# A change to a kernel

A Trainium2 kernel in Tile for eight cores. Each change is traced through the code before it is run; then its result is given, and at the end why.

## The inputs

From the reference program:

~~~python
kernel_name = 'mk_conv_preact_d2_conv_nhwc1024_r4_c8eeff'
~~~

The reference program's inputs, by name, type and shape, before any split over the cores:

~~~text
x: bfloat16 [32, 16, 16, 256]
L0_conv_Wq: bfloat16 [256, 256]
L0_conv_Wk: bfloat16 [256, 256]
L0_conv_Wv: bfloat16 [256, 256]
L0_conv_bv: bfloat16 [256]
L0_conv_Wo: bfloat16 [256, 256]
L0_conv_bo: bfloat16 [256]
L0_conv_logit_scale: bfloat16 [16, 1, 1]
L0_conv_cpb_w1: bfloat16 [128, 2]
L0_conv_cpb_b1: bfloat16 [128]
L0_conv_cpb_w2: bfloat16 [16, 128]
L1_conv_w_qkv0: bfloat16 [256, 768]
L1_conv_w_out0: bfloat16 [256, 256]
L1_conv_w_qkv1: bfloat16 [256, 768]
L1_conv_w_out1: bfloat16 [256, 256]
~~~

## The kernel

This version passes the check below.

~~~python
import math
from contextlib import ExitStack
import numpy as np
import ml_dtypes
from concourse.kernels.custom_comms.operand import get_peer_info
from concourse.libnrt import ArmIdentity
from concourse import mybir
import concourse.bass as bass
F32 = mybir.dt.float32
BF = mybir.dt.bfloat16
AF = mybir.ActivationFunctionType
ALU = mybir.AluOpType
NI = 4
SKEW = 3
P2P = (2, 3)
NODE = 128
PAS = {a.logical: a.pa for a in (ArmIdentity(i, n=NODE) for i in range(NODE))}
SAFE = 4.0
def input_shard_spec():
    return {"x": (("core_a", "core_b", "hbm"), None, None, None)}
def _consts():
    p = np.arange(128)
    cols = {}
    parts = []
    n = 0
    def add(name, a):
        nonlocal n
        full = np.zeros((128, a.shape[1]), np.float32)
        full[: a.shape[0]] = a
        cols[name] = (n, a.shape[1])
        n += a.shape[1]
        parts.append(full)
    q = np.arange(128)
    w, r, c = q // 64, (q // 8) % 8, q % 8
    src = r * 16 + (8 * w + c + 4) % 16
    P1 = np.zeros((128, 128))
    P1[src, q] = 1
    add("P1", P1)
    add("ident", np.eye(128))
    add("P2", P1.T)
    ss = np.zeros((128, 2, 32))
    for ch in range(2):
        for j in range(32):
            ss[:, ch, j] = (j % 16) == ch * 8 + p // 16
    add("ss", ss.reshape(128, 64))
    bd = ((p[:, None] % 32) // 16 == np.arange(32)[None, :] // 16) / 16.0
    add("bd", bd)
    vm = np.zeros((128, 2, 256))
    for s in range(2):
        vm[:, s, :] = (((p // 16) % 2) == s)[:, None]
    add("vm", vm.reshape(128, 512))
    m = np.zeros((16, 16), np.int32)
    cnt = 0
    for hs in ((0, -8), (-8, -4), (-4, None)):
        for ws in ((0, -8), (-8, -4), (-4, None)):
            m[hs[0] : hs[1], ws[0] : ws[1]] = cnt
            cnt += 1
    m = m.reshape(2, 8, 2, 8).transpose(0, 2, 1, 3).reshape(2, 2, 64)
    wm = np.zeros((2, 64, 2, 64))
    for t in range(2):
        for ww in range(2):
            wm[ww, :, t, :] = m[t, ww][:, None] == m[t, ww][None, :]
    add("wm", wm.reshape(128, 128))
    bi = np.zeros((64, 2, 2, 128))
    hc = p // 16
    for ch in range(2):
        for par in range(2):
            for j in range(32):
                bi[j, ch, par] = (hc + ch * 8 == j % 16) & (hc % 2 == par)
        for j in range(16):
            bi[32 + j, ch, 0] = hc + ch * 8 == j
    add("bi", bi.reshape(64, 512))
    add("one2", np.ones((2, 128)))
    qd = ((q // 8) % 8 // 4) * 2 + (q % 8) // 4
    ga = np.zeros((128, 128))
    for g in range(4):
        for ww in range(2):
            ga[32 * g + 8 * ww] = w == ww
            for k in range(4):
                ga[32 * g + 8 * ww + 1 + k] = (w == ww) & (qd == k)
    add("ga", ga)
    cb = np.concatenate(parts, 1).astype(ml_dtypes.bfloat16)
    grp = (p[:, None] // 8 == p[None, :] // 8).astype(np.float32)
    G = grp / 8.0
    v = np.arange(7, -8, -1, dtype=np.float32) / 7 * 8.0
    f = np.sign(v) * np.log2(np.abs(v) + 1.0) / 3.0
    f = np.broadcast_to(f, (128, 15))
    mk = np.zeros((128, 4))
    for k in range(2):
        mk[:, k] = (p // 16) % 2 == k
        mk[:, 2 + k] = (p // 32) % 2 == k
    cf = np.concatenate([G, mk], 1).astype(np.float32)
    f = np.array(f, np.float32)
    pen = np.zeros((128, 2, 4, 64))
    qd = qd[:64]
    for t in range(2):
        for ww in range(2):
            for k in range(4):
                ok = wm[ww, np.argmax(qd == k), t, :]
                for g in range(4):
                    pen[32 * g + 8 * ww + 1 + k, t] = (ok - 1) * 4096.0
    pen = pen.reshape(128, 512).astype(ml_dtypes.bfloat16)
    return cb, cols, cf, pen, f
def kernel(tc, ins, outs):
    nc = tc.nc
    out = outs[0]
    x = ins["x"]
    cb_np, cols, cf_np, pen_np, f_np = _consts()
    cb_d = nc.inline_tensor(cb_np, name="cb_tab")
    cf_d = nc.inline_tensor(cf_np, name="cf_tab")
    f_d = nc.inline_tensor(f_np, name="f_tab")
    pen_d = nc.inline_tensor(pen_np, name="pen_tab")
    with ExitStack() as es:
        const = es.enter_context(tc.sbuf_pool(name="const", bufs=1))
        big = es.enter_context(tc.sbuf_pool(name="big", bufs=1))
        wk = es.enter_context(tc.sbuf_pool(name="wk", bufs=1))
        sm = es.enter_context(tc.sbuf_pool(name="sm", bufs=8))
        ps = es.enter_context(tc.psum_pool(name="ps", bufs=4))
        pS = es.enter_context(tc.psum_pool(name="pS", bufs=1))
        x_sb = const.tile([128, NI, 2, 256], BF, name="x_sb")
        cb = const.tile([128, cb_np.shape[1]], BF, name="cb")
        cf = const.tile([128, cf_np.shape[1]], F32, name="cf")
        w4 = const.tile([128, 4, 2, 256], BF, name="w4")
        xf = x.rearrange("b h w c -> (h w) b c")
        def ld_x(eng, dst, b0, b1, part):
            if part == 0:
                eng.dma_start(out=dst[:, b0:b1, 0, :], in_=xf[64:192, b0:b1])
            elif part == 1:
                eng.dma_start(out=dst[0:64, b0:b1, 1, :], in_=xf[192:256, b0:b1])
            else:
                eng.dma_start(out=dst[64:128, b0:b1, 1, :], in_=xf[0:64, b0:b1])
        def ld_w(eng, dst, i):
            nm_ = ["Wq", "Wk", "Wv", "Wo"][i]
            eng.dma_start(out=dst[:, i, :, :], in_=ins["L0_conv_" + nm_].rearrange("(a p) i -> p a i", p=128))
        def ld_small(engs, small):
            ls, w1, b1, w2, f15 = small
            engs[0].dma_start(out=w1[:], in_=ins["L0_conv_cpb_w1"][:, :])
            engs[1].dma_start(out=b1[:], in_=ins["L0_conv_cpb_b1"].rearrange("(p o) -> p o", o=1))
            engs[0].dma_start(out=f15[:], in_=f_d[:, :])
            engs[2].dma_start(out=ls[0:16, :], in_=ins["L0_conv_logit_scale"].rearrange("h a b -> h (a b)"))
            engs[3].dma_start(out=w2[:], in_=ins["L0_conv_cpb_w2"][:, :])
        def small_tiles(pool, tag):
            return [
                pool.tile([p, n], dt, name=nm_, tag=nm_ if tag is None else f"{tag}{nm_}")
                for p, n, nm_, dt in (
                    (16, 1, "ls", BF),
                    (128, 2, "w1", BF),
                    (128, 1, "b1", BF),
                    (16, 128, "w2", BF),
                    (128, 15, "f15", F32),
                )
            ]
        tc.mark_branch_hint_location("row_maxima", "LikelyTaken", [mybir.EngineType.PE])
        small = small_tiles(const, None)
        lsr = const.tile([1, 16], BF, name="lsr")
        bv = const.tile([128, 2], BF, name="bv")
        bo = const.tile([1, 256], BF, name="bo")
        nc.sync.dma_start(out=lsr[:], in_=ins["L0_conv_logit_scale"].rearrange("h a b -> (a b) h"))
        nc.scalar.dma_start(out=cb[:, 0:256], in_=cb_d[:, 0:256])
        ld_x(nc.sync, x_sb, 0, 1, 0)
        ld_x(nc.scalar, x_sb, 0, 1, 1)
        ld_x(nc.sync, x_sb, 0, 1, 2)
        nc.scalar.preload_act_table_set("natural_log_exp_and_others")
        ld_small([nc.gpsimd, nc.gpsimd, nc.gpsimd, nc.gpsimd], small)
        nc.gpsimd.dma_start(out=cf[:], in_=cf_d[:, :])
        ld_w(nc.sync, w4, 0)
        ld_w(nc.scalar, w4, 1)
        for i in range(3):
            ld_x(nc.sync, x_sb, 1, 2, i)
        ld_w(nc.scalar, w4, 2)
        nc.sync.dma_start(out=cb[:, 256:], in_=cb_d[:, 256:])
        for i in range(3):
            ld_x(nc.sync, x_sb, 2, NI, i)
        ld_w(nc.sync, w4, 3)
        nc.gpsimd.dma_start(out=bv[:], in_=ins["L0_conv_bv"].rearrange("(c p) -> p c", p=128))
        nc.gpsimd.dma_start(out=bo[:], in_=ins["L0_conv_bo"].rearrange("(o c) -> o c", o=1))
        wqkv = const.tile([128, 2, 2, 768], BF, name="wqkv")
        wout = const.tile([128, 2, 2, 256], BF, name="wout")
        for i in range(2):
            nc.sync.dma_start(out=wqkv[:, i, :, :], in_=ins[f"L1_conv_w_qkv{i}"].rearrange("(k p) o -> p k o", p=128))
        for i in range(2):
            nc.sync.dma_start(out=wout[:, i, :, :], in_=ins[f"L1_conv_w_out{i}"].rearrange("(k p) o -> p k o", p=128))
        class K:
            pass
        def views(cb, cf, x, w4, small):
            def C(name):
                o, n = cols[name]
                return cb[:, o : o + n]
            K.ident, K.P1, K.P2, K.bd, K.one2, K.ga = C("ident"), C("P1"), C("P2"), C("bd"), C("one2"), C("ga")
            K.ssm = C("ss").rearrange("p (c j) -> p c j", c=2)
            K.vm = C("vm").rearrange("p (s c) -> p s c", s=2)
            K.wm = C("wm").rearrange("p (t n) -> p t n", t=2)
            K.bi = C("bi").rearrange("p (c a n) -> p c a n", c=2, a=2)
            K.G1, K.mq = cf[:, 0:128], cf[:, 130:132]
            K.x, K.w4 = x, w4
            K.ls, K.w1, K.b1, K.w2, K.f15 = small
        wz = const.tile([128, 512], BF, name="wz")
        nc.vector.memset(wz[:], 0.0)
        pw = ps.tile([128, 512], F32, name="pw", tag="mm")
        for i in range(5):
            nc.tensor.matmul(pw[:], wz[:, 0:128], wz[:], start=True, stop=True)
        epsb = const.tile([128, 1], F32, name="epsb")
        nc.vector.memset(epsb[:], 1e-5)
        c40 = const.tile([128, 1], F32, name="c40")
        nc.vector.memset(c40[:], 40.0)
        marks = {}
        m8 = const.tile([128, 1], F32, name="m8")
        nc.vector.memset(m8[:], -8.0)
        lsf = const.tile([64, 1], F32, name="lsf")
        nc.vector.memset(lsf[:], 8.0 * math.log(2.0))
        nm = const.tile([128, NI, 512], BF, name="nm")
        nc.vector.memset(nm[:], 0.0)
        lmax = const.tile([1, 1], F32, name="lmax")
        nc.vector.tensor_reduce(lmax[:], lsr[:], axis=mybir.AxisListType.X, op=ALU.max)
        flag = const.tile([1, 1], mybir.dt.int32, name="flag")
        nc.vector.tensor_scalar(flag[:], lmax[:], SAFE, None, op0=ALU.is_gt)
        wT = const.tile([128, 2, 4, 256], BF, name="wT")
        def weight_T(i):
            pt = ps.tile([128, 2, 256], BF, name="pt", tag="mm")
            for k in range(2):
                for a in range(2):
                    nc.tensor.transpose(pt[:, k, a * 128 : (a + 1) * 128], K.w4[:, i, a, k * 128 : (k + 1) * 128], K.ident)
            if i % 2:
                nc.scalar.copy(wT[:, :, i, :], pt[:])
            else:
                nc.vector.tensor_copy(wT[:, :, i, :], pt[:])
        E = const.tile([128, 4, 2, 4, 64], BF, name="E")
        th = const.tile([128, 16, 64], F32, name="th")
        def log_scale():
            nc.vector.tensor_scalar(
                lsf[0:16, :], K.ls[:], math.log(100.0), 8.0 * math.log(2.0), op0=ALU.min, op1=ALU.add
            )
        def setup_sigma(loop=False):
            w1f = const.tile([128, 3], F32, name="w1f", tag="w1f")
            nc.vector.tensor_copy(w1f[:, 0:2], K.w1[:])
            nc.vector.tensor_copy(w1f[:, 2:3], K.b1[:])
            pre = const.tile([128, 15, 15], F32, name="pre", tag="pre")
            pre2 = const.tile([128, 15, 15], F32, name="pre2", tag="pre2")
            nc.vector.tensor_scalar(
                pre[:], K.f15[:].unsqueeze(2).to_broadcast([128, 15, 15]), w1f[:, 0:1], w1f[:, 2:3], op0=ALU.mult, op1=ALU.add
            )
            nc.vector.scalar_tensor_tensor(
                pre2[:], K.f15[:].unsqueeze(1).to_broadcast([128, 15, 15]), w1f[:, 1:2], pre[:], op0=ALU.mult, op1=ALU.add
            )
            hT = const.tile([128, 8, 15, 8], BF, name="hT", tag="hT")
            for cn in range(8):
                if cn % 2:
                    nc.scalar.activation(hT[:, cn], pre2[:, :, 7 - cn : 15 - cn], AF.Relu)
                else:
                    nc.vector.tensor_scalar_max(hT[:, cn], pre2[:, :, 7 - cn : 15 - cn], 0.0)
            w2p = ps.tile([128, 16], BF, name="w2p", tag="mm")
            nc.tensor.transpose(w2p[:], K.w2[:], K.ident[0:16, 0:16])
            w2T = const.tile([128, 16], BF, name="w2T", tag="w2T")
            nc.vector.tensor_copy(w2T[:], w2p[:])
            yield
            thv = th[:].rearrange("p (g c a) n -> p c g a n", g=4, c=2)
            if loop:
                with tc.For_i(0, 8, 1) as rn:
                    hs = wk.tile([128, 8, 8, 8], BF, name="hs", tag="B1")
                    nc.vector.tensor_copy(hs[:], hT[:, :, bass.ds(7 - rn, 8), :])
                    pb = ps.tile([128, 8, 16], F32, name="pb", tag="mm")
                    for cn in range(8):
                        for w in range(2):
                            nc.tensor.matmul(
                                pb[w * 64 : w * 64 + 64, cn, :],
                                hs[:, cn].rearrange("p a b -> p (a b)"),
                                w2T[:],
                                start=True,
                                stop=True,
                            )
                    for c in range(2):
                        nc.vector.tensor_scalar(
                            thv[:, c, :, :, bass.ds(rn * 8, 8)],
                            pb[:].rearrange("p n (c g a) -> p c g a n", c=2, g=4)[:, c],
                            -40.0,
                            40.0,
                            op0=ALU.max,
                            op1=ALU.add,
                        )
            for half in range(0 if loop else 2):
                pb = ps.tile([128, 32, 16], F32, name="pb", tag="mm")
                for nn in range(32):
                    n = half * 32 + nn
                    rn, cn = n // 8, n % 8
                    lt = hT[:, cn, 7 - rn : 15 - rn, :].rearrange("p a b -> p (a b)")
                    for w in range(2):
                        marks["pb"] = nc.tensor.matmul(pb[w * 64 : w * 64 + 64, nn, :], lt, w2T[:], start=True, stop=True)
                for c in range(2):
                    nc.scalar.activation(
                        thv[:, c, :, :, half * 32 : half * 32 + 32],
                        pb[:].rearrange("p n (c g a) -> p c g a n", c=2, g=4)[:, c],
                        AF.Relu,
                        bias=c40[:],
                    )
            yield
            yield
            yield
            with ExitStack() as order:
                if not loop:
                    order.enter_context(tc.issue_after(marks["a"].ins))
                for hv in [slice(0, 16)] if loop else [slice(0, 8), slice(8, 16)]:
                    thf = th[:, hv].rearrange("p h n -> p (h n)")
                    nc.scalar.activation(thf, thf, AF.Exp, scale=-1.0, bias=c40[:])
                    nc.scalar.activation(thf, thf, AF.Ln, bias=1.0)
                    nc.scalar.activation(thf, thf, AF.Exp, scale=-1.0)
        def setup_E():
            yield from setup_sigma()
            e0 = const.tile([128, 4, 4, 64], BF, name="e0")
            for hv in (slice(0, 2), slice(2, 4)):
                nc.scalar.activation(
                    e0[:, hv].rearrange("p g c n -> p (g c n)"),
                    th[:, hv.start * 4 : hv.stop * 4].rearrange("p h n -> p (h n)"),
                    AF.Exp,
                    scale=16.0,
                    bias=m8[:],
                )
                for g in range(hv.start, hv.stop):
                    for t in range(2):
                        nc.gpsimd.tensor_tensor(
                            E[:, g, t], e0[:, g], K.wm[:, t].unsqueeze(1).to_broadcast([128, 4, 64]), op=ALU.mult
                        )
            yield
        xc = const.tile([128, NI, 2, 256], F32, name="xc")
        def setup_c():
            bvb = const.tile([128, 2, 128], BF, name="bvb")
            nc.gpsimd.tensor_copy(bvb[:], bv[:].unsqueeze(2).to_broadcast([128, 2, 128]))
            cp = ps.tile([128, 256], F32, name="cp", tag="mm")
            for k in range(2):
                nc.tensor.matmul(cp[:], bvb[:, k, :], wT[:, k, 3, :], start=(k == 0), stop=False)
            nc.tensor.matmul(cp[:], K.one2[0:1, :], bo[:], start=False, stop=True)
            cs = const.tile([128, 256], F32, name="cs")
            nc.scalar.copy(cs[:], cp[:])
            for i in range(NI):
                nc.gpsimd.tensor_add(xc[:, i], x_sb[:, i], cs[:].unsqueeze(1).to_broadcast([128, 2, 256]))
        vaug = [const.tile([128, 2, 16, 17], BF, name=f"vaug{i}") for i in range(NI)]
        every = big.tile([128, NI, 8, 512], BF, name="every")
        o_all = big.tile([128, NI, 2, 256], BF, name="o_all")
        def group_norm_T(src_tok, perm, b):
            pt = ps.tile([128, 2, 256], BF, name="pt2", tag="mm")
            for k in range(2):
                for t in range(2):
                    nc.tensor.transpose(
                        pt[:, k, t * 128 : (t + 1) * 128], src_tok[:, t, k * 128 : (k + 1) * 128], perm
                    )
            xT = wk.tile([128, 2, 256], BF, name="xT", tag=f"A{b}")
            nc.vector.tensor_copy(xT[:], pt[:])
            yield
            st = sm.tile([128, 2, 6], F32, name="st")
            ag = sm.tile([128, 2, 2], F32, name="ag")
            sv = sm.tile([128, 2, 1], F32, name="sv")
            for k in range(2):
                nc.vector.bn_stats(st[:, k], xT[:, k, :])
            for k in range(2):
                nc.vector.bn_aggr(ag[:, k], st[:, k])
            nc.vector.tensor_mul(sv[:], ag[:, :, 0:1], ag[:, :, 0:1])
            nc.vector.tensor_add(ag[:, :, 1:2], ag[:, :, 1:2], sv[:])
            gp = ps.tile([128, 2, 2], F32, name="gp", tag="mm")
            with ExitStack() as order:
                if "pb" in marks:
                    order.enter_context(tc.issue_after(marks.pop("pb").ins))
                nc.tensor.matmul(gp[:].rearrange("p a b -> p (a b)"), K.G1, ag[:].rearrange("p a b -> p (a b)"), start=True, stop=True)
            yield
            mm = sm.tile([128, 2], F32, name="mm_")
            m2 = sm.tile([128, 2], F32, name="m2")
            a = sm.tile([128, 2], F32, name="a")
            nc.scalar.copy(mm[:], gp[:, :, 0])
            nc.scalar.square(m2[:], gp[:, :, 0])
            nc.vector.tensor_sub(m2[:], gp[:, :, 1], m2[:])
            nc.scalar.activation(m2[:], m2[:], AF.Ln, bias=epsb[:])
            marks["a"] = nc.scalar.activation(a[:], m2[:], AF.Exp, scale=-0.5)
            xn = wk.tile([128, 2, 256], BF, name="xn", tag=f"B{b}")
            for k in range(2):
                nc.vector.tensor_scalar(
                    xn[:, k, :], xT[:, k, :], mm[:, k : k + 1], a[:, k : k + 1], op0=ALU.subtract, op1=ALU.mult
                )
            yield
            return xn
        def values(b, xn):
            va = vaug[b]
            pv = ps.tile([128, 2, 256], F32, name="pv", tag="mm")
            for t in range(2):
                for k in range(2):
                    nc.tensor.matmul(
                        pv[:, t, :], xn[:, k, t * 128 : (t + 1) * 128], wT[:, k, 2, :], start=(k == 0), stop=(k == 1)
                    )
            nc.scalar.copy(va[:, :, :, 0:16], pv[:].rearrange("p t (h e) -> p t h e", h=16))
        def front(b, with_v, xi):
            xn = yield from group_norm_T(xi, K.P1, b)
            qk = wk.tile([128, 2, 2, 256], BF, name="qk", tag=f"F{b}")
            for i in range(2):
                pq = ps.tile([128, 2, 256], F32, name="pq", tag="mm")
                for mch in range(2):
                    for k in range(2):
                        nc.tensor.matmul(
                            pq[:, mch, :], wT[:, k, i, mch * 128 : (mch + 1) * 128], xn[:, k, :], start=(k == 0), stop=(k == 1)
                        )
                nc.scalar.copy(qk[:, i], pq[:])
            sq = wk.tile([128, 2, 2, 256], BF, name="sq", tag=f"G{b}")
            for i in range(2):
                (nc.gpsimd if with_v and b else nc.vector).tensor_mul(sq[:, i], qk[:, i], qk[:, i])
            yield
            if with_v:
                values(b, xn)
                yield
            if b == 0 and with_v:
                log_scale()
            pss = ps.tile([64, 256], F32, name="pss", tag="mm")
            for i in range(2):
                for k in range(2):
                    nc.tensor.matmul(pss[i * 32 : i * 32 + 32, :], K.ssm[:, k, :], sq[:, i, k, :], start=(k == 0), stop=(k == 1))
            r = wk.tile([64, 256], BF, name="r", tag=f"R{b}")
            rl = wk.tile([64, 256], F32, name="rl", tag=f"D{b}")
            nc.vector.tensor_scalar_max(rl[:], pss[:], 1e-24)
            nc.scalar.activation(rl[:], rl[:], AF.Ln, scale=65536.0)
            nc.scalar.activation(r[:], rl[:], AF.Exp, scale=-0.5, bias=lsf[:])
            yield
            qh = wk.tile([128, 2, 2, 256], BF, name="qh", tag=f"G{b}")
            kh = wk.tile([128, 2, 256], BF, name="kh", tag=f"C{b}")
            prk = ps.tile([128, 2, 256], F32, name="prk", tag="mm")
            for c in range(2):
                nc.tensor.matmul(prk[:, c, :], K.bi[32:48, c, 0, :], r[32:48, :], start=True, stop=True, tile_position=(32, 0))
            nc.vector.tensor_mul(kh[:], qk[:, 1], prk[:])
            for c in range(2):
                prq = ps.tile([128, 2, 256], F32, name="prq", tag="mm")
                for a in range(2):
                    nc.tensor.matmul(prq[:, a, :], K.bi[0:16, c, a, :], r[0:16, :], start=True, stop=True, tile_position=(0, 0))
                nc.vector.tensor_mul(qh[:, c], qk[:, 0, c, :].unsqueeze(1).to_broadcast([128, 2, 256]), prq[:])
            yield
            S = [pS.tile([128, 2, 2, 2, 64], F32, name=f"S{g}") for g in range(4)]
            if with_v:
                for g in range(4):
                    nc.tensor.matmul(
                        S[g][:].rearrange("p t c a n -> p (t c a n)"),
                        K.ga[g * 32 : g * 32 + 32, :],
                        nm[g * 32 : g * 32 + 32, b, :],
                        start=True,
                        stop=False,
                        tile_position=(g * 32, 0),
                    )
            for c in range(2):
                for t in range(2):
                    for w in range(2):
                        o = t * 128 + w * 64
                        for g in range(4):
                            last = nc.tensor.matmul(
                                S[g][w * 64 : w * 64 + 64, t, c],
                                kh[g * 32 : g * 32 + 32, c, o : o + 64],
                                qh[g * 32 : g * 32 + 32, c, :, o : o + 64],
                                start=not with_v,
                                stop=not with_v or c + t == 2,
                                tile_position=(g * 32, w * 64),
                            )
            if with_v and b == 0:
                marks["S"] = last
            yield
            return S
        def layer0(b):
            S = yield from front(b, True, K.x[:, b])
            va = vaug[b]
            pe = wk.tile([128, 4, 512], BF, name="pe", tag=f"I{b}")
            P = wk.tile([128, 4, 2, 2, 2, 64], BF, name="P", tag=f"H{b}")
            for g in range(4):
                nc.scalar.activation(pe[:, g], S[g][:].rearrange("p t c a n -> p (t c a n)"), AF.Exp)
                nc.vector.tensor_mul(
                    P[:, g].rearrange("p t c a n -> p (t c a n)"), pe[:, g], E[:, g].rearrange("p t c n -> p (t c n)")
                )
            yield
            osb = wk.tile([128, 2, 256], BF, name="osb", tag=f"A{b}")
            for t in range(2):
                po = ps.tile([128, 16, 17], F32, name="po", tag="mm")
                for g in range(4):
                    for c in range(2):
                        for a in range(2):
                            h = c * 8 + g * 2 + a
                            for w in range(2):
                                sl = slice(w * 64, w * 64 + 64)
                                nc.tensor.matmul(
                                    po[sl, h, :],
                                    P[sl, g, t, c, a, :],
                                    va[sl, t, h, :],
                                    start=True,
                                    stop=True,
                                    tile_position=(w * 64, w * 64),
                                )
                rec = sm.tile([128, 16, 1], F32, name="rec")
                nc.vector.reciprocal(rec[:], po[:, :, 16:17])
                nc.vector.tensor_mul(
                    osb[:, t, :].rearrange("p (h e) -> p h e", h=16), po[:, :, 0:16], rec[:].to_broadcast([128, 16, 16])
                )
            yield
            pT = ps.tile([128, 2, 256], BF, name="pT", tag="mm")
            for t in range(2):
                for k in range(2):
                    nc.tensor.transpose(pT[:, k, t * 128 : (t + 1) * 128], osb[:, t, k * 128 : (k + 1) * 128], K.P2)
            oT = wk.tile([128, 2, 256], BF, name="oT", tag=f"B{b}")
            nc.vector.tensor_copy(oT[:], pT[:])
            yield
            pz = ps.tile([128, 2, 256], F32, name="pz", tag="mm")
            for t in range(2):
                for k in range(2):
                    nc.tensor.matmul(
                        pz[:, t, :], oT[:, k, t * 128 : (t + 1) * 128], wT[:, k, 3, :], start=(k == 0), stop=(k == 1)
                    )
            x1 = wk.tile([128, 2, 256], BF, name="x1", tag=f"J{b}")
            nc.vector.tensor_add(x1[:], pz[:], xc[:, b])
            yield
            return x1
        def layer1(b, x1):
            xr = yield from group_norm_T(x1, K.ident, b)
            xcl = wk.tile([128, 2, 256], BF, name="xcl", tag=f"C{b}")
            nc.gpsimd.tensor_copy(
                xcl[:].rearrange("p k (j i) -> p k j i", j=16), xr[:].rearrange("p k (i j) -> p k j i", j=16)
            )
            order = [(1, xr), (0, xcl)]
            qm = wk.tile([128, 2, 4, 256], BF, name="qm", tag=f"F{b}")
            kv = wk.tile([128, 2, 2, 512], BF, name="kv", tag=f"G{b}")
            km = wk.tile([128, 2, 2, 8, 2, 32], BF, name="km", tag=f"I{b}")
            for br, xn in order:
                for t in range(2):
                    pk = ps.tile([128, 512], F32, name="pk", tag="mm")
                    for k in range(2):
                        nc.tensor.matmul(
                            pk[:], xn[:, k, t * 128 : (t + 1) * 128], wqkv[:, br, k, 256:768], start=(k == 0), stop=(k == 1)
                        )
                    nc.scalar.copy(kv[:, br, t, :], pk[:])
                    nc.gpsimd.tensor_mul(
                        km[:, br, t],
                        kv[:, br, t, 0:256].rearrange("p (h e) -> p h e", h=8).unsqueeze(2).to_broadcast([128, 8, 2, 32]),
                        K.vm[:, :, 0:32].unsqueeze(1).to_broadcast([128, 8, 2, 32]),
                    )
                yield
                for hh in range(2):
                    pq = ps.tile([128, 2, 256], F32, name="pq1", tag="mm")
                    for hq in range(2):
                        for k in range(2):
                            nc.tensor.matmul(
                                pq[:, hq, :], wq2[:, br, k, hh * 2 + hq, :], xn[:, k, :], start=(k == 0), stop=(k == 1)
                            )
                    for s in range(2):
                        nc.scalar.activation(
                            qm[:, br, hh * 2 : hh * 2 + 2].rearrange("p h (i s j) -> p h i s j", s=2, j=16)[:, :, :, s, :],
                            pq[:].rearrange("p h (i s j) -> p h i s j", s=2, j=16)[:, :, :, s, :],
                            AF.Copy,
                            scale=K.mq[:, s : s + 1],
                        )
                yield
            M = [pS.tile([128, 2, 2, 4, 32], F32, name=f"M{g}", tag=f"S{g}") for g in range(4)]
            for br, xn in order:
                for t in range(2):
                    for hq in range(4):
                        for hp in range(2):
                            h = hq * 2 + hp
                            for g in range(4):
                                sl = slice(g * 32, g * 32 + 32)
                                nc.tensor.matmul(
                                    M[g][hp * 64 : hp * 64 + 64, br, t, hq],
                                    km[sl, br, t, h].rearrange("p s e -> p (s e)"),
                                    kv[sl, br, t, 256 + h * 32 : 288 + h * 32],
                                    start=True,
                                    stop=True,
                                    tile_position=(g * 32, hp * 64),
                                )
                yield
            Ms = wk.tile([128, 4, 2, 2, 4, 32], BF, name="Ms", tag=f"H{b}")
            for g in range(4):
                nc.vector.tensor_mul(
                    Ms[:, g].rearrange("p b t c e -> p (b t c) e"),
                    M[g][:].rearrange("p b t c e -> p (b t c) e"),
                    K.bd.unsqueeze(1).to_broadcast([128, 16, 32]),
                )
            yield
            oTs = [None, None]
            for br, xn in order:
                pO = ps.tile([128, 2, 256], F32, name="pO", tag="mm")
                for g in range(4):
                    for t in range(2):
                        o = t * 128 + g * 32
                        for hq in range(4):
                            for hp in range(2):
                                cg = (hq % 2) * 2 + hp
                                sl = slice(hp * 64, hp * 64 + 64)
                                nc.tensor.matmul(
                                    pO[cg * 32 : cg * 32 + 32, hq // 2, o : o + 32],
                                    Ms[sl, g, br, t, hq, :],
                                    qm[sl, br, hq, o : o + 32],
                                    start=True,
                                    stop=True,
                                    tile_position=(hp * 64, cg * 32),
                                )
                oT = wk.tile([128, 2, 256], BF, name=f"oT1_{br}", tag=f"{'DA'[br]}{b}")
                if br == 0:
                    nc.scalar.copy(
                        oT[:].rearrange("p k (i j) -> p k i j", j=16), pO[:].rearrange("p k (j i) -> p k i j", j=16)
                    )
                else:
                    nc.scalar.copy(oT[:], pO[:])
                oTs[br] = oT
                yield
            py = ps.tile([128, 2, 256], F32, name="py", tag="mm")
            for t in range(2):
                for j, (br, k) in enumerate([(1, 0), (1, 1), (0, 0), (0, 1)]):
                    nc.tensor.matmul(
                        py[:, t, :], oTs[br][:, k, t * 128 : (t + 1) * 128], wout[:, br, k, :], start=(j == 0), stop=(j == 3)
                    )
                if b == NI - 1:
                    nc.vector.tensor_add(o_all[:, b, t], py[:, t], x1[:, t])
            if b < NI - 1:
                nc.vector.tensor_add(o_all[:, b], py[:], x1[:])
        def run(gen):
            while True:
                try:
                    next(gen)
                except StopIteration as e:
                    return e.value
        def row_maxima():
            cb_g = wk.tile([128, cb_np.shape[1]], BF, name="cb_g", tag="G2")
            cf_g = wk.tile([128, cf_np.shape[1]], F32, name="cf_g", tag="A2")
            x_g = wk.tile([128, NI, 2, 256], BF, name="x_g", tag="H2")
            w4_g = wk.tile([128, 2, 2, 256], BF, name="w4_g", tag="I2")
            sm_g = small_tiles(wk, "g")
            nc.sync.dma_start(out=cb_g[:], in_=cb_d[:, :])
            nc.sync.dma_start(out=cf_g[:], in_=cf_d[:, :])
            for i in range(3):
                ld_x(nc.sync, x_g, 0, NI, i)
            for i in range(2):
                ld_w(nc.sync, w4_g, i)
            ld_small([nc.sync] * 4, sm_g)
            views(cb_g, cf_g, x_g, w4_g, sm_g)
            for i in range(2):
                weight_T(i)
            run(setup_sigma(True))
            log_scale()
            pen = wk.tile([128, 512], BF, name="pen", tag="D1")
            nc.sync.dma_start(out=pen[:], in_=pen_d[:, :])
            LB = [wk.tile([128, 4, 4, 64], F32, name=f"LB{t}", tag=f"{'GH'[t]}1") for t in range(2)]
            wmb = wk.tile([128, 2, 64], F32, name="wmb", tag="J1")
            nc.vector.tensor_scalar(wmb[:], K.wm, 30000.0, -30008.0, op0=ALU.mult, op1=ALU.add)
            for t in range(2):
                for g in range(4):
                    nc.vector.scalar_tensor_tensor(
                        LB[t][:, g],
                        th[:, g * 4 : g * 4 + 4, :],
                        16.0,
                        wmb[:, t].unsqueeze(1).to_broadcast([128, 4, 64]),
                        op0=ALU.mult,
                        op1=ALU.add,
                    )
            mxz = wk.tile([128, 4, 128], BF, name="mxz", tag="F1")
            nc.vector.memset(mxz[:], 0.0)
            with tc.For_i(0, NI, 1) as b:
                xi = wk.tile([128, 2, 256], BF, name="xi", tag="J2")
                nc.vector.tensor_copy(xi[:].unsqueeze(1), x_g[:, bass.ds(b, 1)])
                S = run(front(0, False, xi))
                for g in range(4):
                    tb = wk.tile([128, 2, 4, 64], BF, name="tb", tag="A1")
                    for t in range(2):
                        nc.vector.tensor_add(tb[:, t], S[g][:, t].rearrange("p c a n -> p (c a) n"), LB[t][:, g])
                    pm = ps.tile([128, 4, 128], BF, name="pm", tag="mm")
                    for tc_ in range(4):
                        nc.tensor.transpose(
                            pm[:, tc_, :],
                            tb[:].rearrange("p t (c a) n -> p (t c) (a n)", c=2)[:, tc_, :],
                            K.ident,
                        )
                    for w in range(2):
                        nc.vector.tensor_reduce(
                            mxz[:, :, 32 * g + 8 * w : 32 * g + 8 * w + 1],
                            pm[:, :, w * 64 : w * 64 + 64],
                            axis=mybir.AxisListType.X,
                            op=ALU.max,
                        )
                pn = ps.tile([128, 4, 128], F32, name="pn", tag="mm")
                for tc_ in range(4):
                    nc.tensor.matmul(pn[:, tc_, :], mxz[:, tc_, :], K.ident, start=True, stop=True)
                nc.vector.tensor_sub(
                    nm[:, bass.ds(b, 1), :], pen[:].unsqueeze(1), pn[:].rearrange("p a n -> p (a n)").unsqueeze(1)
                )
        ov = out.rearrange("(r b) h w c -> b (h w) r c", b=NI)
        def image(b):
            x1 = yield from layer0(b)
            yield from layer1(b, x1)
            stores = [[(slice(64, 192), slice(0, 128))], [(slice(192, 256), slice(0, 64)), (slice(0, 64), slice(64, 128))]]
            ev = every[:, b].rearrange("p r (t c) -> p t r c", t=2)
            parts = [slice(0, 256), slice(256, 512)] if b == NI - 1 else [slice(0, 512)]
            sems = cc.sems[b : b + len(parts)]
            oc = o_all[:, b].rearrange("p t c -> p (t c)")
            if b in P2P:
                for arm in tc.SwitchCoreId([mybir.EngineType.Pool], n=NODE):
                    rank = arm.logical % 8
                    home = get_peer_info(arm.pa, PAS[arm.logical - rank])
                    for part, sem in zip(parts, sems):
                        cc.remote_dma(
                            every[:, b, rank, part],
                            oc[:, part],
                            remote_sem=sem,
                            pid=home.peer_pid,
                            routing_id=home.peer_routing_id,
                            dma_engine_mask=home.peer_dma_mask,
                        )
                    if rank == 0:
                        senders = [PAS[arm.logical + r] for r in range(8)]
                        inc = sum(bin(get_peer_info(pa, arm.pa).peer_dma_mask).count("1") for pa in senders)
                        for part, sem in zip(parts, sems):
                            cc.wait_inc(sem, inc, acquire=[every[:, b, :, part]])
            else:
                inc = cc.remote_dma_broadcast_einops(every[:, b], oc, remote_sem=sems[0], repeat="R p f -> S p R f")
                cc.wait_inc(sems[0], inc, acquire=[every[:, b]])
            for t in range(2):
                for rows, p in stores[t]:
                    nc.sync.dma_start(out=ov[b, rows], in_=ev[p, t])
            yield
        wq2 = const.tile([128, 2, 2, 4, 128], BF, name="wq2")
        def setup_q():
            for i in range(2):
                for k in range(2):
                    nc.gpsimd.tensor_copy(
                        wq2[:, i, k].rearrange("p c (h s e) -> p (c h) s e", h=2, s=2),
                        wqkv[:, i, k, 0:256].rearrange("p (h e) -> p h e", h=8).unsqueeze(2).to_broadcast([128, 8, 2, 32]),
                    )
        def setup():
            e = setup_E()
            next(e)
            weight_T(0)
            weight_T(1)
            weight_T(2)
            yield
            yield from e
            setup_q()
        def late_setup():
            with tc.issue_after(marks["S"].ins):
                weight_T(3)
                setup_c()
            yield
        big_scale = nc.values_load(flag[0:1, 0:1], min_val=0, max_val=1)
        with tc.If(big_scale > 0, preferred_fallthrough_block=True, label="row_maxima"):
            row_maxima()
        tc.no_sync_barrier()
        views(cb, cf, x_sb, w4, small)
        for i in range(2):
            pw = ps.tile([128, 512], F32, name="pw", tag="mm")
            nc.tensor.matmul(pw[:], wz[:, 0:128], wz[:], start=True, stop=True)
        for v in vaug:
            nc.gpsimd.memset(v[:], 1.0)
        for b in P2P:
            nc.gpsimd.memset(every[:, b], 0.0)
        with tc.collective(replica_groups=[list(range(8))], shared_outs=[every[:]], sems=NI + 1) as cc:
            first = setup()
            next(first)
            gens = [(0, image(0)), (0, first), (8, late_setup())] + [(b * SKEW, image(b)) for b in range(1, NI)]
            tick = 0
            while gens:
                for st, g in list(gens):
                    if tick >= st:
                        try:
                            next(g)
                        except StopIteration:
                            gens.remove((st, g))
                tick += 1
~~~

## The check

Each version is built for the chip and then run in the instruction-level simulator with its race detector on. The run must end, and the outputs must be finite and agree with the reference within bounds. A version can fail by a data race, a semaphore race, a deadlock, NaN or inf, wrong values, a read of memory that it has not written, or a refusal by the build. The simulator fills memory that was never written with NaN and refuses most reads of bytes that still belong to an earlier tile. Tile gives a tile its slot at its first write; tiles of one tag take their slots in the order in which the code first writes them, while other ready work may be reordered; a deadlock over slots is found when the kernel is built. The race detector takes semaphore waits and drains, with what follows from them, as order. Queue order serves between TensorE's matmuls and transposes, except in the row-tile case below; on another engine it does not order a compute instruction's write after an earlier compute instruction's read, whatever the distance. It also counts as data races, when nothing orders them, two engines on one PSUM bank and 32-partition quadrant, reads included; two matmuls from different row tiles of one tiling mode into one bank and quadrant; and two Pool instructions in which different Q7 cores both read or both write the same 16 partitions, the cores being counted from each operand's start partition. A wait on an engine's compute instruction covers its earlier compute instructions. Most reads of SBUF or PSUM bytes last written under another tensor's name are refused, padding included.

## Change 1, to the kernel above

~~~diff
--- before.py
+++ after.py
@@ -11,7 +11,7 @@
 AF = mybir.ActivationFunctionType
 ALU = mybir.AluOpType
 NI = 4
-SKEW = 3
+START = (0, 3, 7, 10)
 P2P = (2, 3)
 NODE = 128
 PAS = {a.logical: a.pa for a in (ArmIdentity(i, n=NODE) for i in range(NODE))}
@@ -209,7 +209,10 @@
         lsf = const.tile([64, 1], F32, name="lsf")
         nc.vector.memset(lsf[:], 8.0 * math.log(2.0))
         nm = const.tile([128, NI, 512], BF, name="nm")
-        nc.vector.memset(nm[:], 0.0)
+        nc.vector.memset(nm[:].bitcast(F32), 0.0)
+        every = big.tile([128, NI, 8, 512], BF, name="every")
+        for b in P2P:
+            nc.vector.memset(every[:, b].bitcast(F32), 0.0)
         lmax = const.tile([1, 1], F32, name="lmax")
         nc.vector.tensor_reduce(lmax[:], lsr[:], axis=mybir.AxisListType.X, op=ALU.max)
         flag = const.tile([1, 1], mybir.dt.int32, name="flag")
@@ -333,7 +336,6 @@
             for i in range(NI):
                 nc.gpsimd.tensor_add(xc[:, i], x_sb[:, i], cs[:].unsqueeze(1).to_broadcast([128, 2, 256]))
         vaug = [const.tile([128, 2, 16, 17], BF, name=f"vaug{i}") for i in range(NI)]
-        every = big.tile([128, NI, 8, 512], BF, name="every")
         o_all = big.tile([128, NI, 2, 256], BF, name="o_all")
         def group_norm_T(src_tok, perm, b):
             pt = ps.tile([128, 2, 256], BF, name="pt2", tag="mm")
@@ -741,12 +743,10 @@
             nc.tensor.matmul(pw[:], wz[:, 0:128], wz[:], start=True, stop=True)
         for v in vaug:
             nc.gpsimd.memset(v[:], 1.0)
-        for b in P2P:
-            nc.gpsimd.memset(every[:, b], 0.0)
         with tc.collective(replica_groups=[list(range(8))], shared_outs=[every[:]], sems=NI + 1) as cc:
             first = setup()
             next(first)
-            gens = [(0, image(0)), (0, first), (8, late_setup())] + [(b * SKEW, image(b)) for b in range(1, NI)]
+            gens = [(0, image(0)), (0, first), (8, late_setup())] + [(START[b], image(b)) for b in range(1, NI)]
             tick = 0
             while gens:
                 for st, g in list(gens):
~~~

### Trace

1. The diff, hunk by hunk.
   - `SKEW = 3` becomes `START = (0, 3, 7, 10)`: the start ticks of images 1, 2, 3 go from 3, 6, 9 to 3, 7, 10.
   - `nm` is cleared through `nm[:].bitcast(F32)`; `every` is now allocated here, and `every[:, 2]` and `every[:, 3]` are cleared on VectorE through an fp32 view, before the `lmax` reduction.
   - The later allocation of `every` goes; its pool `big` and shape stay.
   - The Pool memsets of `every[:, b]` go; `gens` reads `START[b]`.

2. Names. Is `SKEW` read anywhere else? Its only use was in `gens`, now replaced. `every` is read in `image` and in `shared_outs=[every[:]]`, both after the new definition. `big` is opened before. `P2P` is a module constant. The loop variable `b` in `for b in P2P` is at kernel level; the functions that use `b` take it as a parameter, and `row_maxima` binds its own. Nothing dangles.

3. The fp32 views. `nm` is [128, 4, 512] bf16: 2048 elements per partition, 4096 bytes, so 1024 fp32. `every[:, b]` is [128, 8, 512] bf16, innermost 512 to 256 fp32, 8192 bytes, starting at 16384 and 24576 bytes into the tile, multiples of 4. The slice is contiguous per partition, and the row pitch 32768 bytes is divisible too. Is a bitcast on a sliced access pattern accepted? The Trainium skill describes zero memsets issued as a 4-byte dtype for whole words at 4-byte-aligned addresses, which these are; fp32 zero has the same bits as bf16 zero pairs. Whether `bitcast` exists on a sliced pattern is a builder matter that the printed lines do not show; the last dimension halves evenly in both.

4. Does the first write under a view count as a write of the tile? The bitcast changes dtype, not tensor, so the bytes are written under `every` and `nm`. `nm` is later read as bf16 in `nm[g * 32 : g * 32 + 32, b, :]`, and written in `row_maxima`; overlap is by bytes, on the same tile. No other-name read arises.

5. Slots. `big` has `bufs=1` and tags by variable name: `every` and `o_all`, one tile each. Moving `every` up changes only the time of its first write. No slot is shared with another tag, so no release is awaited. The total of SBUF is unchanged: the same 32768 bytes per partition.

6. Remote writes against the clear. Images 2 and 3 use `cc.remote_dma(every[:, b, rank, part], ...)`, which lands in the home core's `every`. Before, Pool memsets stood just ahead of `tc.collective(... shared_outs=[every[:]] ...)`; now VectorE memsets stand earlier, before `tc.If`. Can a peer write before the local clear? The shared output is declared to the collective, and its ready signals (a collective's peers wait for them) must follow the local accesses of `every`. Tile tracks a write by any engine on that tile, so the ready signal waits on VectorE as it waited on Pool. The clear also lies before the `If` and `tc.no_sync_barrier()`, so it is earlier, not later. Closed by `shared_outs=[every[:]]`.

7. Who reads the cleared bytes? On ranks other than 0 the stores read `ev[p, t]` of `every[:, b]` that no remote write fills; zeros make them written. Slices 2 and 3 are both still cleared in full, [128, 8, 512]. Slices 0 and 1 are filled by the broadcast and need none.

8. The generator order. Per image the first ticks are: `group_norm_T` yields three times, then `front`. `late_setup` at tick 8 needs `marks["S"]`. Image 0 begins at tick 0: yields at ticks 0, 1, 2 (norm), 3 (sq), 4 (values), 5 (r), 6 (qh), and S is built at tick 7. So it is set before tick 8, unaffected. `setup` pops through its stages: `marks["a"]` is set by image 0 at tick 2, the last stage of `setup_sigma` runs later, at tick 4; unchanged up to tick 5.

9. PSUM tags. `S{g}` has one slot, shared by `S` and `M`. Does the new skew reverse use? Image b with start s allocates S at s+7 and reads it at s+8 (`layer0` follows the yield after S). `layer0` then yields at s+8 (P), 9 (osb), 10 (oT), 11 (x1); the next tick starts `layer1`: norm at 12, 13, 14, branches at 15 to 18, M at 19, Ms read at 20.

   S writes: ticks 7, 10, 14, 17; reads 8, 11, 15, 18. M writes: 19, 22, 26, 29; reads 20, 23, 27, 30.

10. Step 9 takes the norm's third yield at 14 and then `qm` work at 15; recount: branch 1 `kv` yield at 15, `qm` at 16, branch 0 at 17, 18, M at 19. That stands. Each read of the S tag is issued before the next write of it: 7/8, 10/11, 14/15, 17/18, 19/20, 22/23, 26/27, 29/30. No wait crosses itself.

11. The `ps` pool, four slots of tag `mm`, is allocated and consumed inside one tick, except `pt2` and `gp`. `gp` is written before one yield and read after it; other images' tiles can come in between, and one that finds no free slot while `gp` holds its own may wait on a read issued later in program order.

12. Step 11 raises a question: does that wait close a cycle? The reads of `gp` are ACT copies that depend only on the `gp` matmul. ACT's queue is ordered by the scheduler by readiness, which takes in data and tag order, and is not pinned to trace order as a whole; of the three uses of `tc.issue_after` (`marks["a"]`, `marks["pb"]`, `marks["S"]`), which fall at ticks up to 8, only `marks["a"]` names an ACT instruction. Only image 2's first stage moves there, from tick 6 to 7, and it takes no edge once `pb` has been popped. A `gp` tile therefore frees without needing its successor.

13. Work tags carry `{b}`, so a shifted start never makes two images share a slot; `sm` has eight buffers, and its tiles live across at most one or two ticks. Semaphores: `cc.sems[b : b + len(parts)]` gives indices 0, 1, 2 and 3 to 4, within `NI + 1 = 5`, and the images still reach their sends in order 0, 1, 2, 3.

14. Engine neighbours. The VectorE memsets precede a reduction of `lsr`, disjoint bytes. The removed Pool memsets leave the `vaug` memsets alone; the waits they carried pass to VectorE by tile tracking.

15. Weighing: no fault follows. The riskiest new access is the early fp32 clear of `every[:, b]` against peers' remote writes, closed by `shared_outs=[every[:]]`; the remaining doubt is the slot order of `mm` under the new starts and the sliced bitcast. The forecast is a pass.

Verdict before the run: it passes the check (chance of passing: 85 in 100).

### Result

The version passed the check.

## Why change 1 passed

A near version read memory that it had not written, or went out of bounds:

~~~text
concourse.bass_interp.WorkerFailure: Worker process crashed during simulation: 2 (exit code 1), 3 (exit code 1), 4 (exit code 1), 6 (exit code 1)
Worker 2 raised RuntimeError: Attempt to read data for sbuf tensor every_186 (id: 36) accessed memory that's uninitialized
(The other workers' errors are in this exception's `raised`, and on stderr.)
~~~

From that version to this one:

~~~diff
--- before.py
+++ after.py
@@ -210,5 +210,8 @@
         nc.vector.memset(lsf[:], 8.0 * math.log(2.0))
         nm = const.tile([128, NI, 512], BF, name="nm")
-        nc.vector.memset(nm[:], 0.0)
+        nc.vector.memset(nm[:].bitcast(F32), 0.0)
+        every = big.tile([128, NI, 8, 512], BF, name="every")
+        for b in P2P:
+            nc.vector.memset(every[:, b].bitcast(F32), 0.0)
         lmax = const.tile([1, 1], F32, name="lmax")
         nc.vector.tensor_reduce(lmax[:], lsr[:], axis=mybir.AxisListType.X, op=ALU.max)
@@ -334,5 +337,4 @@
                 nc.gpsimd.tensor_add(xc[:, i], x_sb[:, i], cs[:].unsqueeze(1).to_broadcast([128, 2, 256]))
         vaug = [const.tile([128, 2, 16, 17], BF, name=f"vaug{i}") for i in range(NI)]
-        every = big.tile([128, NI, 8, 512], BF, name="every")
         o_all = big.tile([128, NI, 2, 256], BF, name="o_all")
         def group_norm_T(src_tok, perm, b):
~~~

The easiest break is the removal of Pool's `nc.gpsimd.memset(every[:, b], 0.0)`. Images 2 and 3 are pushed only to the home core, rank 0 of each group of eight: `cc.remote_dma(every[:, b, rank, part], ...)` with `pid=home.peer_pid`. Yet every core runs `nc.sync.dma_start(out=ov[b, rows], in_=ev[p, t])`. On the other seven cores no transfer fills `every[:, 2]` and `every[:, 3]`, so a local write must.

`nc.vector.memset(every[:, b].bitcast(F32), 0.0)` is that write. Each slice is 8 × 512 bf16, 8192 bytes per partition, or 2048 fp32, starting 16384 and 24576 bytes into the tile, so all of it is covered.

The near version lacks these lines, and its message says `every_186` was read uninitialized, with workers 2, 3, 4 and 6 listed and rank 0 not. The stores are likely the reads, as the message does not name the instruction. The deciding rule is the check's: a read of memory the kernel has not written is, in most cases, refused.

On rank 0 the early clear must precede the peers' pushes. `shared_outs=[every[:]]` declares the buffer to the collective, and the clear comes before it in the code. The passing run reported no race. The new `START` ticks leave the order of the `S{g}` slots sound, each read issued before the next write.

On a chip. No chip run of this version is shown, and a pass in the simulator leaves that open.

The trace in hindsight. The forecast was right. Step 7 decided it: only rank 0 receives images 2 and 3, and the clear covers both slices in full.

Step 8's "at tick 4" is false: after three bare yields the last stage of `setup_sigma` runs at tick 3, still after `marks["a"]` at tick 2.

Steps 9 and 10 miss a yield: the `M` loop yields once per branch, so image b writes `M` at s+19 and s+20 and reads it for `Ms` at s+21. The last `M` writes fall at ticks 20, 23, 27 and 30 and the reads at 21, 24, 28 and 31, not at 20, 23, 27 and 30; each read still comes before the next image's first `M` write, at 22, 26 and 29.

Step 11's "except `pt2` and `gp`" is false for `pt2`, whose copy to `xT` precedes the yield; only `gp` crosses a tick.

Step 12's "Only image 2's first stage moves there" is false: its second stage moves too, from tick 7 to 8. Its "The reads of `gp` are ACT copies" is false as well: `nc.vector.tensor_sub(m2[:], gp[:, :, 1], m2[:])` reads `gp` on VectorE and also needs the `m2` that ACT's square wrote, though neither waits for a later `mm` tile.

The result settles two open doubts: the bitcast of a sliced pattern was accepted, and the `mm` slots did not deadlock.

To carry over. When a change moves or removes the clear of a buffer that peers fill on one core only, check that every core which later reads it still writes all those bytes first, and that the clear stays ahead of the collective that shares it.
